# A change to a kernel

A Trainium2 kernel in raw Bass. Each change is traced through the code before it is run; then its result is given, and at the end why.

## The inputs

From the reference program:

~~~python
kernel_name = 'mk_adaln_d1_jaxref_r2_58bae6'
_drawn_inputs = setup_inputs
def setup_inputs(seed: int=0):
    np.random.seed(seed)
    _w = jnp.asarray
    def _L0_attn_setup():
        import jax, jax.numpy as jnp
        import numpy as np
        B, T, D, H = (4, 512, 512, 16)
        key = jax.random.key(seed)
        ks = jax.random.split(key, 7)
        x = jax.random.normal(ks[0], (B, T, D), dtype=jnp.float32)
        scale = 0.02
        Wq = jax.random.normal(ks[1], (D, D), dtype=jnp.float32) * scale
        Wk = jax.random.normal(ks[2], (D, D), dtype=jnp.float32) * scale
        Wv = jax.random.normal(ks[3], (D, D), dtype=jnp.float32) * scale
        bq = jax.random.normal(ks[4], (D,), dtype=jnp.float32) * scale
        bk = jax.random.normal(ks[5], (D,), dtype=jnp.float32) * scale
        bv = jax.random.normal(ks[6], (D,), dtype=jnp.float32) * scale
        temperature = jnp.ones((H, 1, 1), dtype=jnp.float32)
        return {'x': x, 'Wq': Wq, 'bq': bq, 'Wk': Wk, 'bk': bk, 'Wv': Wv, 'bv': bv, 'temperature': temperature}
    _L0_attn_in = _L0_attn_setup()
    def _L0_ffn_setup():
        import jax, jax.numpy as jnp
        import numpy as np
        CAPACITY_FACTOR = 0.5
        key = jax.random.key(seed)
        ks = jax.random.split(key, 5)
        B, S, D, F = (4, 2048, 512, 2048)
        scale_in = 1.0 / np.sqrt(D)
        scale_ff = 1.0 / np.sqrt(F)
        return {'hidden_states': jax.random.normal(ks[0], (B, S, D), dtype=jnp.float32), 'w_router': jax.random.normal(ks[1], (D,), dtype=jnp.float32) * scale_in, 'W1': jax.random.normal(ks[2], (D, F), dtype=jnp.float32) * scale_in, 'b1': jnp.zeros((F,), dtype=jnp.float32), 'W2': jax.random.normal(ks[3], (F, D), dtype=jnp.float32) * scale_ff, 'b2': jnp.zeros((D,), dtype=jnp.float32)}
    _L0_ffn_in = _L0_ffn_setup()
    _L0_c = _w((lambda *s: np.random.randn(*s).astype(np.float32) * 0.05)(8, 512))
    _L0_wmod = _w((lambda *s: np.random.randn(*s).astype(np.float32) * 0.05)(512, 6 * 512) * 512 ** (-0.5))
    _d = {'L0_attn_x': _L0_attn_in['x'], 'L0_attn_Wq': _L0_attn_in['Wq'], 'L0_attn_bq': _L0_attn_in['bq'], 'L0_attn_Wk': _L0_attn_in['Wk'], 'L0_attn_bk': _L0_attn_in['bk'], 'L0_attn_Wv': _L0_attn_in['Wv'], 'L0_attn_bv': _L0_attn_in['bv'], 'L0_attn_temperature': _L0_attn_in['temperature'], 'L0_ffn_w_router': _L0_ffn_in['w_router'], 'L0_ffn_W1': _L0_ffn_in['W1'], 'L0_ffn_b1': _L0_ffn_in['b1'], 'L0_ffn_W2': _L0_ffn_in['W2'], 'L0_ffn_b2': _L0_ffn_in['b2'], 'L0_c': _L0_c, 'L0_wmod': _L0_wmod}
    _x0 = _d['L0_attn_x']
    _d['L0_attn_x'] = jax.random.normal(jax.random.fold_in(jax.random.key(seed), 1), (8, 1024, 512), dtype=_x0.dtype)
    del _x0
    return _d
def setup_inputs(seed=0):
    import zlib
    import numpy as np
    out = dict(_drawn_inputs(seed))
    spreads = {'L0_attn_temperature': (1.0, 0.6), 'L0_ffn_b1': (0.0, 0.8), 'L0_ffn_b2': (0.0, 0.711)}
    factors = {'L0_attn_Wq': 6.634,
     'L0_attn_bq': 8.0,
     'L0_attn_Wk': 7.442,
     'L0_attn_bk': 8.0,
     'L0_attn_Wv': 7.631,
     'L0_attn_bv': 8.0}
    for name, (base, spread) in spreads.items():
        noise = np.random.default_rng([zlib.crc32(name.encode()), seed]).standard_normal(out[name].shape)
        drawn = base * np.exp(spread * noise) if base else spread * noise
        out[name] = jnp.asarray(drawn.astype(out[name].dtype))
    for name, factor in factors.items():
        out[name] = (out[name] * factor).astype(out[name].dtype)
    return out
~~~

## The kernel

This version passes the check below. Parts that the changes do not touch are left out, as marked.

~~~python
from contextlib import ExitStack
import concourse.bass as bass
from concourse import mybir
P = 128
B, T, D = 8, 1024, 512
H = 16
DH = D // H
F = 2048
KEEP = T // 2
CC = D // P
FC = F // P
HG = P // DH
TG = HG * DH * 2
SUBS = 2
PAIRS = SUBS * (T // P)
GB = T // TG
NG = B * GB
NQ = T // P
WS = 64.0
# ... lines 20 to 23 left out
GATE_MIN = 0.25
# ... lines 25 to 35 left out
        def sb(name, shape, dt=F32):
            return ctx.enter_context(nc.sbuf_tensor(name, shape, dt))
        def sem(name):
            return ctx.enter_context(nc.semaphore(name))
# ... lines 40 to 42 left out
        self.earlier = sb("earlier", [P, P], BF16)
# ... lines 44 to 49 left out
        self.before = sb("before", [P, TB])
# ... lines 51 to 79 left out
def find_slots(nc, dve, r, tokens_b, count):
# ... lines 81 to 88 left out
    nc.vector.scalar_tensor_tensor(out=r.slot[:], in0=r.rank[:], scalar=r.first[:, 0:1], in1=r.drop[:],
                                   op0=ALU.add, op1=ALU.add).then_inc(r.s_slot, 1)
    nc.vector.tensor_scalar(r.first[:], r.first[:], float(KEEP), None, ALU.add).then_inc(r.s_rank, 1)
# ... lines 92 to 96 left out
def block_phases(nc, x, w_qkv, b_qkv, temperature, w_router, w_ffn, c, w_mod, out, h_rows, mod_rows, sel_rows, score_rows, r):
    scores = r.scores
    Wq, Wk, Wv = w_qkv
    bq, bk, bv = b_qkv
    W1, b1, W2, b2 = w_ffn
# ... lines 102 to 106 left out
    with ExitStack() as ctx:
        def sb(name, shape, dt):
            return ctx.enter_context(nc.sbuf_tensor(name, shape, dt))
        def pb(name, shape):
            return ctx.enter_context(nc.psum_tensor(name, shape, F32))
        def sem(name):
            return ctx.enter_context(nc.semaphore(name))
        W_LEN, H_LEN, S_LEN, KV_LEN = 2 * CC * D, 2 * CC * 2 * P, 2 * HG * 2 * D, 4 * D
        room1 = sb("room1", [P, 2 * CC * F], F16)
        room2 = sb("room2", [P, 2 * FC * D], F16)
        room3 = sb("room3", [P, 2, CC, D], F32)
        assert 3 * W_LEN + 2 * H_LEN == 2 * CC * F and S_LEN + 4 * KV_LEN == 2 * FC * D
        wq16, wk16, wv16 = (room1[:, i * W_LEN:(i + 1) * W_LEN].rearrange("p (z c n) -> p z c n", z=2, c=CC) for i in range(3))
        ident = sb("ident", [P, P], F32)
        bq_col = sb("bq_col", [P, CC], F32)
# ... lines 122 to 127 stand in the diff
        mod_now = sb("mod_now", [P, 2 * CC], F32)
        rows = sb("rows", [P, 4, D], F32)
        minus_half = sb("minus_half", [P, 2], F32)
        warm = sb("warm", [P, 1], F32)
        xt = [room3[:, (i + 1) // 2, 2 * ((i + 1) % 2):2 * ((i + 1) % 2) + 2, :] for i in range(3)] + [sb("xt3", [P, SUBS, D], F32)]
        xhat = room3[:, 0, 0:2, :]
        stats1 = sb("stats1", [P, SUBS, 6], F32)
        mv1 = sb("mv1", [P, SUBS, 2], F32)
        var1 = sb("var1", [P, SUBS], F32)
        nmean1 = sb("nmean1", [P, SUBS], F32)
        rstd1 = sb("rstd1", [P, SUBS], F32)
        hT16 = [room1[:, 3 * W_LEN + i * H_LEN:3 * W_LEN + (i + 1) * H_LEN].rearrange("p (a c n) -> p a c n", a=2, c=CC) for i in range(2)]
        k16, v16 = (room2[:, S_LEN + i * KV_LEN:S_LEN + (i + 1) * KV_LEN].rearrange("p (a n) -> p a n", a=2) for i in range(2))
        hT32 = room2[:, S_LEN + 2 * KV_LEN:S_LEN + 3 * KV_LEN].bitcast(F32).rearrange("p (c n) -> p c n", c=CC)
        kv32 = [room2[:, S_LEN + 3 * KV_LEN + i * 2 * D:S_LEN + 3 * KV_LEN + (i + 1) * 2 * D].bitcast(F32) for i in range(2)]
        stacks = [room2[:, 0:S_LEN].rearrange("p (k h n) -> p k h n", k=2, h=HG), sb("stacks1", [P, 2, HG, 2 * D], F16)]
        qT = [sb(f"qT{i}", [P, CC, 2 * P], F32) for i in range(2)]
        qn = sb("qn", [P, 2, 2, 2, DH], F32)
# ... lines 146 to 149 left out
        x2 = [sb(f"x2_{i}", [P, SUBS, D], F32) for i in range(2)]
        stats2 = sb("stats2", [P, SUBS, 6], F32)
        mv2 = sb("mv2", [P, SUBS, 2], F32)
        var2 = sb("var2", [P, SUBS], F32)
        nmean2 = sb("nmean2", [P, SUBS], F32)
        rstd2 = sb("rstd2", [P, SUBS], F32)
# ... lines 156 to 166 stand in the diff
        w1_16 = room1[:].rearrange("p (z c n) -> p z c n", z=2, c=CC)
        w2_16 = room2[:].rearrange("p (z f n) -> p z f n", z=2, f=FC)
        stage = room3
        b1_col = sb("b1_col", [P, FC], F32)
# ... lines 171 to 174 left out
        f_hi0 = qT[0][:].rearrange("p c n -> p (c n)").bitcast(F16).rearrange("p (c n) -> p c n", c=CC)
# ... lines 176 to 178 left out
        hs = [k_bias[:], late[:, 2 * CC * KEEP:].bitcast(F32).rearrange("p (k n) -> p k n", k=KT)]
# ... lines 180 to 190 left out
        s_b = sem("s_b")
# ... lines 192 to 208 left out
        acc_out = sem("acc_out")
        y_gb = sem("y_gb")
        y_w = sem("y_w")
# ... lines 212 to 217 stand in the diff
        s_x = [sem(f"s_x{i}") for i in range(4)]
        s_ga = sem("s_ga")
        s_rows = sem("s_rows")
        s_modst = sem("s_modst")
        s_stk = [[[sem(f"s_stk{k}{i}{s}") for s in range(SUBS)] for i in range(2)] for k in range(2)]
        s_st = [sem(f"s_st{i}") for i in range(2)]
        s_id = sem("s_id")
        s_idle = sem("s_idle")
        s_const = sem("s_const")
# ... lines 227 to 243 stand in the diff
        s_bn1 = sem("s_bn1")
        s_agg1 = sem("s_agg1")
        s_var1 = sem("s_var1")
        s_r1 = sem("s_r1")
        s_xhat = sem("s_xhat")
# ... lines 249 to 251 left out
        s_ht = sem("s_ht")
        kv_pe = sem("kv_pe")
        kv_evac = sem("kv_evac")
# ... lines 255 to 258 left out
        q_evac = sem("q_evac")
# ... lines 260 to 265 left out
        acc_free = sem("acc_free")
# ... lines 267 to 276 left out
        wm_stage = [probs[:, 2 * j:2 * j + 2, :].rearrange("p a (b n) -> p (a b) n", n=D) for j in range(4)]
        wm_stage += [stacks[1][:, j].bitcast(F32).rearrange("p a n -> p (a n)").rearrange("p (c n) -> p c n", c=CC) for j in range(2)]
        w_stage = [stacks[0][:, j].bitcast(F32).rearrange("p a n -> p (a n)").rearrange("p (c n) -> p c n", c=CC) for j in range(2)]
        w_stage += [hbuf[:].rearrange("p a b n -> p (a b) n")]
        bk_stage = kv32[1]
# ... lines 282 to 308 left out
            for par in range(2):
                body(B // 2 - 1, par, False, par == 1, True)
        def n_of(bb, par, per, off):
# ... lines 312 to 319 stand in the diff
                sp.sem_inc(s_st[i], 16)
            sp.dma_start(c_sb[:], c).then_inc(s_c, 16)
            def load_x(i, n):
                for h2 in range(2):
# ... lines 324 to 356 stand in the diff
            def store_rows(n, par):
                for h2 in range(2):
                    for t in range(2):
# ... lines 360 to 370 stand in the diff
            def store_scores(k):
                with nc.allow_non_contiguous_dma(reason="4 byte scores, a few thousand in all"):
                    sp.dma_start(score_rows[k].rearrange("(t p) -> p t", p=P), scores[:, bass.ds(k * TB + 2, TB)]).then_inc(s_sc, 16)
            def load_scores(bat):
                sp.dma_start(r.srow[:], score_rows[bat].partition_broadcast(P)).then_inc(r.s_srow, 16)
            def load_kept(bb, par):
                with nc.allow_non_contiguous_dma(reason="number and weight of 512 tokens"):
                    sp.wait_ge(r.s_sel, n_of(bb, par, 16 * TB, 16 * TB))
                    sp.dma_start(kept[:, par], sel_b[bb * 2 + par]).then_inc(s_kept[par], 16)
            def load_weights(j):
                k = j // 2
                if j % 2 == 0:
                    src = W1[:, k * D:(k + 1) * D].rearrange("(c p) n -> p c n", p=P)
                else:
                    src = W2[k * 4 * P:(k + 1) * 4 * P, :].rearrange("(k p) n -> p k n", p=P)
                if j >= 2:
                    sp.wait_ge(w_lo, j - 1)
                sp.dma_start(stage[:, j % 2], src).then_inc(s_stage[j], 16)
            def body(b, last):
# ... lines 390 to 392 left out
                for g in range(GB):
                    if g == 0:
                        sp.wait_ge(acc_free, b * (GB * SUBS) + 2)
                        sp.dma_start(rows[:, 0, :], mod_rows[b, 0].partition_broadcast(P)).then_inc(s_ga, 16)
# ... lines 397 to 437 left out
            def ffn(bb, par, first, last, peeled):
                sp.wait_ge(y_done, n_of(bb, par, KT, 0) + 1)
                sp.dma_start(gb_row[:, par], mod_rows[bb * 2 + par, 3].partition_broadcast(P)).then_inc(s_gb[par], 16)
# ... lines 441 to 451 left out
        def _(pe):
            def scores_of(b, g, p, h2):
                v = ring_at(p, h2)
                hq, i = 2 * (p // NQ) + h2, p % NQ
                pe.wait_ge(slot_free, freed(b, g, v))
                for half in range(2):
                    mm = nc.tensor.matmul(slot(g, v)[:, half * D:(half + 1) * D],
# ... lines 459 to 479 stand in the diff
                        yield
                mm.then_inc(q_pe, 1)
            def transposes(dst):
                for cc in range(CC):
                    for s in range(SUBS):
                        mm = nc.tensor.transpose(dst[:, (cc * SUBS + s) * P:(cc * SUBS + s + 1) * P],
                                                 xhat[:, s, cc * P:(cc + 1) * P], ident[:])
                mm.then_inc(t_pe, 1)
            def whole(piece):
                for _ in piece:
                    pass
            def products(p):
                i = p % NQ
                for h2 in range(2):
                    for half in range(2):
                        at = DH * (2 * h2 + half)
                        mm = nc.tensor.matmul(acc[at:at + DH, :], qn[:, (p // 2) % 2, p % 2, h2, :],
                                              probs[:, (2 * p + h2) % PROBS, half * D:(half + 1) * D],
# ... lines 498 to 546 stand in the diff
                    pe.wait_ge(s_gh[par], bb * (16 * KT) + 16 * KT)
                for kt in range(KT):
                    mm = nc.tensor.transpose(dst[:, kt * P:(kt + 1) * P], hs[par][:, kt, cc * P:(cc + 1) * P], ident[:])
                mm.then_inc(ft_pe, 1)
            def body(b, last):
                for g in range(GB):
# ... lines 553 to 556 left out
                    for p in range(PAIRS):
# ... lines 558 to 562 left out
                        if p in (LAG, LAG + NQ):
                            pe.wait_ge(acc_free, b * (GB * SUBS) + g * SUBS + (p - LAG) // NQ + 2)
                        products((p - LAG) % PAIRS).then_inc(pv_done, 1)
                        scores_of(b, g, p, 1)
                        if end:
                            if p in KEPT_AT:
                                cc = KEPT_AT.index(p)
                                if cc == 0:
                                    pe.wait_ge(q_evac, 2 * NG)
# ... lines 572 to 574 left out
                        elif p < 12:
                            if p % 3 == 0:
                                if p == 0:
                                    pe.wait_ge(s_ht, b * GB + g + 2)
                                    pe.wait_ge(q_evac, n2)
# ... lines 580 to 606 left out
            def ff1(bb, par, f):
# ... lines 608 to 611 left out
                for t, (cc, a, z) in enumerate(terms):
                    mm = nc.tensor.matmul(ff[f % 2], w1_16[:, z, cc, f * P:(f + 1) * P], fT16[par][a][:, cc, :],
                                          start=(t == 0), stop=(t == len(terms) - 1))
                mm.then_inc(ff1_pe, 1)
            def ff2_of(bb, par, f):
# ... lines 617 to 621 left out
                for kt in range(KT):
                    for t, (a, z) in enumerate(((0, 0), (0, 1), (1, 0))):
                        mm = nc.tensor.matmul(ff2[kt], g16[:, f % 2, a, kt * P:(kt + 1) * P], w2_16[:, z, f, :],
                                              start=(f == 0 and t == 0), stop=(f == FC - 1 and t == 2))
                mm.then_inc(ff2_pe, 1)
            def ffn(bb, par, first, last, peeled):
# ... lines 628 to 630 left out
                for f in range(FC):
# ... lines 632 to 634 left out
                    if not last and f >= FC - CC:
                        cc, nb, npar = f - (FC - CC), bb + (par == 1), 1 - par
                        if first and cc == 1:
                            pe.wait_ge(acc_free, 2 * NG + 1)
# ... lines 639 to 641 left out
                ff2_of(bb, par, FC - 1)
            batches(pe, ffn)
        @block.scalar
# ... lines 645 to 657 stand in the diff
                for cc in range(CC):
                    a = nc.scalar.activation(hT32[:, cc, :].rearrange("q (t h d) -> q h t d", t=2, h=HG),
# ... lines 660 to 670 stand in the diff
                u = 2 * p + h2
                act.wait_ge(max_done, unit_no(b, g, u))
                if h2 == 0:
                    act.wait_ge(pv_done, pair_no(b, g, p))
                nc.scalar.activation(probs[:, u % PROBS, :], slot(g, ring_at(p, h2)), ACT.Exp,
                                     bias=nmax[:, u % PROBS:u % PROBS + 1],
# ... lines 677 to 690 stand in the diff
                if j % 2 == 0:
                    dst = w1_16[:, 0, :, k * D:(k + 1) * D]
                else:
                    dst = w2_16[:, 0, 4 * k:4 * (k + 1), :]
                nc.scalar.activation(dst, stage[:, j % 2], ACT.Identity, scale=WS).then_inc(w_hi, 1)
            def kept_high(bb, par, cc, src):
                act.wait_ge(ft_pe, n_of(bb, par, CC, cc + 1))
                nc.scalar.activation(fT16[par][0][:, cc, :], src, ACT.Identity).then_inc(ft_hi, 1)
            def body(b, last):
                for g in range(GB):
# ... lines 701 to 703 left out
                    for p in range(PAIRS):
# ... lines 705 to 709 left out
                        if last and g == 1 and p == 0:
                            act.wait_ge(s_dot, 2 * (NG - 3))
                            nc.scalar.activation(r.e_neg[:, 0:LAST * TB], scores[:, 2:2 + LAST * TB], ACT.Exp, scale=-1.0).then_inc(s_exps, 1)
# ... lines 713 to 735 left out
            def ffn(bb, par, first, last, peeled):
                for f in range(FC):
                    act.wait_ge(g_split, n_of(bb, par, FC, f + 1))
                    act.wait_ge(ff1_pe, n_of(bb, par, FC, f + 1))
                    nc.scalar.activation(g32[:, f % 2, :], ff[f % 2], ACT.Gelu_apprx_tanh, bias=b1_col[:, f:f + 1],
                                         scale=1.0 / WS).then_inc(gelu_done, 1)
# ... lines 742 to 747 left out
                    if first and f == 6:
                        act.wait_ge(s_dot, 2 * NG + 2)
                        nc.scalar.activation(r.e_neg[:, LAST * TB:], scores[:, 2 + LAST * TB:], ACT.Exp, scale=-1.0).then_inc(s_exps, 1)
# ... lines 751 to 759 left out
            act.wait_ge(s_b, 16)
            batches(act, ffn)
        @block.vector
        def _(dve):
# ... lines 764 to 770 left out
            dve.sem_inc(g_split, 2)
            nc.vector.memset(rsum[:], 1.0)
            nc.vector.memset(qT[1][:], 0.0)
# ... lines 774 to 786 stand in the diff
            def stats_of_x(buf, s, loads):
                dve.wait_ge(s_x[buf], loads)
                nc.vector.bn_stats(stats1[:, s, :], xt[buf][:, s, :]).then_inc(s_bn1, 1)
            def aggregate(count):
                wait_alone(s_bn1, count * 2)
                for s in range(SUBS):
                    st = nc.vector.bn_aggr(mv1[:, s, :], stats1[:, s, :])
                st.then_inc(s_agg1, 1)
# ... lines 795 to 848 stand in the diff
                                               accum_out=scores[:, bass.ds(b * (2 * GB) + 2 * g + s, 1)]).then_inc(s_dot, 1)
            def gated(b, g, s):
# ... lines 851 to 853 left out
                nc.vector.tensor_tensor(x2[g % 2][:, s, :], acc[:], rows[:, 0, :], ALU.mult).then_inc(acc_free, 1)
            def stats_of_x2(b, g, s):
                dve.wait_ge(x2_done, b * GB + g + 1)
                nc.vector.bn_stats(stats2[:, s, :], x2[(g + 1) % 2][:, s, :]).then_inc(s_bn2, 1)
            def aggregate2(b, g):
                wait_alone(s_bn2, b * (2 * GB) + 2 * (g + 1))
                for s in range(SUBS):
                    st = nc.vector.bn_aggr(mv2[:, s, :], stats2[:, s, :])
                st.then_inc(s_agg2, 1)
            def q_over_sums(b, g, quad):
# ... lines 864 to 866 left out
                nc.vector.reciprocal(rinv[:, par, :], rsum[:, par, :]).then_inc(inv_done, 1)
                if quad == 0:
                    dve.wait_ge(q_evac, b * (2 * GB) + 2 * (g + 1))
                dve.wait_ge(inv_done, b * (GB * PAIRS // 2) + g * (PAIRS // 2) + quad + 2)
                at = (i // CC) * P + s * 2 * DH
                nc.vector.tensor_tensor(
                    qn[:, par], qT[g % 2][:, i % CC:i % CC + 2, at:at + 2 * DH].rearrange("p c (h j) -> p c h j", j=DH),
                    rinv[:, par, :].rearrange("p (c h) -> p c h", c=2).unsqueeze(3).broadcast_to([P, 2, 2, DH]),
                    ALU.mult).then_inc(qn_done, 1)
            dve.wait_ge(s_xhat, 2)
# ... lines 877 to 882 stand in the diff
                dve.wait_ge(s_exps, count)
                nc.vector.tensor_scalar(r.e_neg[:, part], r.e_neg[:, part], 1.0, None, ALU.add).then_inc(s_tok, 1)
                dve.wait_ge(s_tok, 2 * count)
                nc.vector.reciprocal(r.tokens[:, part, 1], r.e_neg[:, part]).then_inc(s_tok, 1)
            def low_part(j):
                k = j // 2
                dve.wait_ge(w_hi, j + 1)
                if j % 2 == 0:
                    hi, lo = (w1_16[:, z, :, k * D:(k + 1) * D] for z in range(2))
                else:
                    hi, lo = (w2_16[:, z, 4 * k:4 * (k + 1), :] for z in range(2))
                nc.vector.scalar_tensor_tensor(out=lo, in0=stage[:, j % 2], scalar=WS, in1=hi, op0=ALU.mult,
# ... lines 895 to 898 left out
            def kept_low(bb, par, cc, src):
                dve.wait_ge(ft_hi, n_of(bb, par, CC, cc + 1))
                nc.vector.tensor_tensor(fT16[par][1][:, cc, :], src, fT16[par][0][:, cc, :], ALU.subtract).then_inc(ft_lo, 1)
# ... lines 902 to 1052 left out
        def _(pool):
# ... lines 1054 to 1061 left out
            for j in range(P // DH):
# ... lines 1063 to 1065 left out
                part = r.earlier[rows_j].rearrange("q (h t d) -> q h t d", h=2, t=2)
# ... lines 1067 to 1076 left out
            def normed(dst, src, mv, var, nmean, rstd, s_agg, s_var, s_r, s_out, count):
                wait_alone(s_agg, count)
                nc.gpsimd.tensor_scalar(nmean[:], mv[:, :, 0], -1.0, None, ALU.mult)
                nc.gpsimd.tensor_scalar(var[:], mv[:, :, 1], EPS, None, ALU.add).then_inc(s_var, 1)
# ... lines 1081 to 1086 left out
            def split_hT(par, count, evacuated):
                wait_alone(*evacuated)
                nc.gpsimd.tensor_scalar(hT16[par][:, 0], hT32[:], 1.0, 1.0, ALU.mult, ALU.mult).then_inc(s_hi, 1)
                pool.wait_ge(s_hi, count)
                nc.gpsimd.tensor_tensor(hT16[par][:, 1], hT32[:], hT16[par][:, 0], ALU.subtract).then_inc(s_ht, 1)
            def split_kv(g, kk, count):
                dst = (k16, v16)[kk // 2][:, :, (kk % 2) * D:(kk % 2 + 1) * D]
                row = k_bias[:, g, :] if kk < 2 else v_bias[:]
                pool.wait_ge(kv_evac, count)
                nc.gpsimd.tensor_tensor(kv32[kk % 2][:], kv32[kk % 2][:], row, ALU.add).then_inc(kv_bias, 1)
                wait_alone(kv_bias, count)
                nc.gpsimd.tensor_scalar(dst[:, 0], kv32[kk % 2][:], 1.0, 1.0, ALU.mult, ALU.mult).then_inc(kv_hi, 1)
                pool.wait_ge(kv_hi, count)
                nc.gpsimd.tensor_tensor(dst[:, 1], kv32[kk % 2][:], dst[:, 0], ALU.subtract).then_inc(kv_split, 1)
            def normed_x(i, count):
                normed(xhat, xt[i], mv1, var1, nmean1, rstd1, s_agg1, s_var1, s_r1, s_xhat, count)
# ... lines 1103 to 1112 stand in the diff
                x2_b = x2[(g + 1) % 2]
                pool.wait_ge(acc_free, b * (GB * SUBS) + g * SUBS + 2)
                nc.gpsimd.tensor_tensor(x2_b[:], x2_b[:], xt[(g + 3) % 4][:], ALU.add).then_inc(x2_done, 1)
            def normed_before(b, g):
                par = (g + 1) % 2
                pool.wait_ge(s_st[par], b * (128 * GB // 2) + 128 * (g // 2) + 16)
                normed(hbuf[:, par], x2[par], mv2, var2, nmean2, rstd2, s_agg2, s_var2, s_r2, s_xh2, b * GB + g + 1)
            def times_row(dst, a, row, op, done):
                nc.gpsimd.tensor_tensor(dst, a, rows[:, row:row + 1, :].broadcast_to([P, SUBS, D]), op).then_inc(s_hm, 1)
                pool.wait_ge(s_hm, done)
            def h_times(b, g):
                h = hbuf[:, (g + 1) % 2]
# ... lines 1125 to 1134 left out
            def base_plus(b, g):
                par = (g + 1) % 2
                nc.gpsimd.tensor_tensor(base[:, par], base[:, par], x2[par][:], ALU.add).then_inc(post_done, 1)
            def behind_qn(b, g, j):
                wait_alone(qn_done, b * (GB * PAIRS // 2) + g * (PAIRS // 2) + j + 2)
            pool.wait_ge(s_modst, 16)
# ... lines 1141 to 1232 left out
def bass_adaln_block(nc, x, Wq, bq, Wk, bk, Wv, bv, temperature, w_router, W1, b1, W2, b2, c, wmod, out):
    h_rows = nc.dram_tensor("h_rows", (B * T, D), F32, kind="Internal").ap()
    mod_rows = nc.dram_tensor("mod_rows", (B, 4, D), F32, kind="Internal").ap()
# ... lines 1236 to 1258 left out
~~~

## The check

Each version is built for the chip and then run in the instruction-level simulator with its race detector on. The run must end, and the outputs must be finite and agree with the reference within bounds. A version can fail by a data race, a semaphore race, a deadlock, NaN or inf, wrong values, a read of memory that it has not written, or a refusal by the build. The simulator fills memory that was never written with NaN and refuses most reads of bytes that still belong to an earlier tile.

## Change 1, to the kernel above

~~~diff
--- before.py
+++ after.py
@@ -122,6 +122,7 @@
         k_bias = sb("k_bias", [P, GB, D], F32)
         v_bias = sb("v_bias", [P, D], F32)
         router_row = sb("router_row", [P, D], F32)
+        temp_all = sb("temp_all", [P, H], F32)
         temp_col = sb("temp_col", [P, GB], F32)
         tempw_col = sb("tempw_col", [P, GB], F32)
         mod_table = sb("mod_table", [P, B + 1, 2 * CC], F32)
@@ -156,11 +157,13 @@
         hbuf = sb("hbuf", [P, 2, SUBS, D], F32)
         base = sb("base", [P, 2, SUBS, D], F32)
         dot_out = sb("dot_out", [P, 2, D], BF16)
-        c_sb, c_e = x2[0][0:B, 0], x2[0][0:B, 1]
+        c_sb = x2[0][0:B, 0]
+        c_exp = sb("c_exp", [P, CC, B], F32)
         cT = sb("cT", [P, CC, B], F32)
-        mod_b = base[0:B].rearrange("b i p d -> b (i p) d")
-        mod_t = qT[0][0:B].rearrange("b (i c) n -> b i (c n)", i=2)
-        sign, size = hbuf[0:B, 0, 0], hbuf[0:B, 0, 1]
+        mod_c = sb("mod_c", [P, CC, B, 4], F32)
+        sign = sb("sign", [P, CC, B], F32)
+        size = sb("size", [P, CC, B], F32)
+        mod_b = base[0:4 * B, 0, 0]
         acc = pb("acc", [P, D])
         sc = pb("sc", [P, SLOTS, 2 * D])
         pj = pb("pj", [P, D])
@@ -212,6 +215,7 @@
         y_done = sem("y_done")
         s_out = [sem(f"s_out{i}") for i in range(2)]
         s_c = sem("s_c")
+        s_bk = sem("s_bk")
         s_in = sem("s_in")
         s_w = [sem(f"s_w{i}") for i in range(3)]
         s_wm = [sem(f"s_wm{i}") for i in range(6)]
@@ -227,17 +231,16 @@
         s_v = sem("s_v")
         s_wsplit = sem("s_wsplit")
         s_ce = sem("s_ce")
-        s_silu = sem("s_silu")
         s_ct = sem("s_ct")
         s_ctc = sem("s_ctc")
         s_mod = sem("s_mod")
-        s_modc = sem("s_modc")
+        s_modg = sem("s_modg")
         s_modv = sem("s_modv")
-        s_mt = sem("s_mt")
         s_zero = sem("s_zero")
         s_sc = sem("s_sc")
         s_exps = sem("s_exps")
         s_tok = sem("s_tok")
+        s_temp = sem("s_temp")
         s_bias = sem("s_bias")
         s_table = sem("s_table")
         s_now = sem("s_now")
@@ -312,8 +315,10 @@
             return bb * (2 * per) + (per * par + off)
         def only(per, off):
             return off
-        def mod_bank(j):
-            return sc[0:B, j // 2, (j % 2) * D:(j % 2 + 1) * D]
+        mod_cols = sc[:, 0, 0:6 * CC * B].rearrange("p (j c b) -> p j c b", j=6, c=CC)
+        mod_rows_ps = sc[0:4 * B, 1, 0:D]
+        kv_first = [pj[:], sc[:, 1, 0:D], sc[:, 1, D:2 * D], acc[:]]
+        q_first = [pj[:], acc[:]]
         @block.sync
         def _(sp):
             for i in range(2):
@@ -324,33 +329,32 @@
                     for t in range(2):
                         at = DH * (2 * h2 + t)
                         sp.dma_start(xt[i][at:at + DH], x_g[n, h2, t]).then_inc(s_x[i], 16)
-            load_x(0, 0)
             def stage_mod(j):
                 m = MOD_ORDER[j]
                 sp.dma_start(wm_stage[j], w_mod[:, m * D:(m + 1) * D].rearrange("(c p) n -> p c n", p=P)).then_inc(s_wm[j], 16)
+            def stage_w(k, w):
+                sp.dma_start(w_stage[k], w.rearrange("(c p) n -> p c n", p=P)).then_inc(s_w[k], 16)
+            load_x(0, 0)
             stage_mod(0)
             stage_mod(1)
-            for k, w in enumerate((Wk, Wv)):
-                sp.dma_start(w_stage[k], w.rearrange("(c p) n -> p c n", p=P)).then_inc(s_w[k], 16)
-            sp.dma_start(bk_stage, bk.partition_broadcast(P)).then_inc(s_in, 16)
+            sp.dma_start(bk_stage, bk.partition_broadcast(P)).then_inc(s_bk, 16)
+            sp.dma_start(temp_all[:], temperature.rearrange("h a b -> (h a b)").partition_broadcast(P)).then_inc(s_bk, 16)
+            stage_w(0, Wk)
+            load_x(1, 1)
+            stage_mod(2)
+            stage_w(1, Wv)
             sp.dma_start(v_bias[:], bv.partition_broadcast(P)).then_inc(s_in, 16)
-            sp.dma_start(router_row[:], w_router.partition_broadcast(P)).then_inc(s_in, 16)
-            with nc.allow_non_contiguous_dma(reason="512 biases and 16 temperatures, once"):
+            with nc.allow_non_contiguous_dma(reason="512 biases, once"):
                 sp.dma_start(bq_col[:], bq.rearrange("(c p) -> p c", p=P)).then_inc(s_in, 16)
-                sp.dma_start(b1_col[:], b1.rearrange("(f p) -> p f", p=P)).then_inc(s_b, 16)
-                t_hq = temperature.rearrange("(g q) a b -> q (g a b)", q=HG)
-                for hq in range(HG):
-                    sp.dma_start(temp_col[DH * hq:DH * (hq + 1), :], t_hq[hq].partition_broadcast(DH)).then_inc(s_in, 16)
-            stage_mod(2)
-            sp.dma_start(w_stage[2], Wq.rearrange("(c p) n -> p c n", p=P)).then_inc(s_w[2], 16)
-            load_x(1, 1)
+            stage_w(2, Wq)
+            load_x(2, 2)
             for j in range(3, 6):
                 stage_mod(j)
-            load_x(2, 2)
-            def replicate(m_par, k, split_count):
+            sp.dma_start(router_row[:], w_router.partition_broadcast(P)).then_inc(s_in, 16)
+            def replicate(m_par, k, split_count, heads=range(HG)):
                 src, parts = ((k16, (0, 0, 1, 1)), (v16, (0, 1, 0, 1)))[k]
                 sp.wait_ge(kv_split, split_count)
-                for hq in range(HG):
+                for hq in heads:
                     for blk in range(P // DH):
                         sp.dma_start(stacks[m_par][DH * blk:DH * (blk + 1), k, hq, :],
                                      src[DH * hq:DH * (hq + 1), parts[blk], :]).then_inc(s_stk[k][m_par][hq // 2], 16)
@@ -360,11 +364,14 @@
                         at = DH * (2 * h2 + t)
                         sp.dma_start(h_g[n, h2, t], hbuf[at:at + DH, par]).then_inc(s_st[par], 16)
                         sp.dma_start(out_g[n, h2, t], base[at:at + DH, par]).then_inc(s_st[par], 16)
-            sp.wait_ge(s_wsplit, 6)
-            replicate(0, 0, 2)
-            replicate(0, 1, 4)
+            sp.wait_ge(s_wsplit, 4)
+            for heads in (range(0, HG // 2), range(HG // 2, HG)):
+                replicate(0, 0, 2, heads)
+                replicate(0, 1, 4, heads)
             sp.wait_ge(s_modv, 1)
-            sp.dma_start(mod_rows, mod_b).then_inc(s_modst, 16)
+            sp.dma_start(mod_rows.rearrange("b r n -> (b r) n"), mod_b).then_inc(s_modst, 16)
+            with nc.allow_non_contiguous_dma(reason="2048 biases, once"):
+                sp.dma_start(b1_col[:], b1.rearrange("(f p) -> p f", p=P)).then_inc(s_b, 16)
             sp.wait_ge(s_modst, 16)
             def number(e):
                 return e if isinstance(e, int) else sp.snap(e)
@@ -459,21 +466,21 @@
                                           stacks[g % 2][:, 0, hq, i * P:(i + 1) * P],
                                           stacks[g % 2][:, 1, hq, half * D:(half + 1) * D], start=True, stop=True)
                 mm.then_inc(score_pe, 1)
-            def kv_slice(par, kk):
+            def kv_slice(par, kk, dst=pj[:]):
                 w, p = (wk16, wv16)[kk // 2], kk % 2
                 terms = [(cc, a, z) for cc in range(CC) for a, z in ((0, 0), (1, 0), (0, 1))]
                 for t, (cc, a, z) in enumerate(terms):
-                    mm = nc.tensor.matmul(pj[:], hT16[par][:, a, cc, p * P:(p + 1) * P], w[:, z, cc, :],
+                    mm = nc.tensor.matmul(dst, hT16[par][:, a, cc, p * P:(p + 1) * P], w[:, z, cc, :],
                                           start=(t == 0), stop=(t == len(terms) - 1))
                     if t in (3, 7):
                         yield
                 mm.then_inc(kv_pe, 1)
-            def q_slice(par, s):
+            def q_slice(par, s, dst=pj[:]):
                 for ci in range(2):
                     co = 2 * s + ci
                     terms = [(cc, a, z) for cc in range(CC) for a, z in ((0, 0), (1, 0), (0, 1))]
                     for t, (cc, a, z) in enumerate(terms):
-                        mm = nc.tensor.matmul(pj[:, ci * 2 * P:(ci + 1) * 2 * P],
+                        mm = nc.tensor.matmul(dst[:, ci * 2 * P:(ci + 1) * 2 * P],
                                               wq16[:, z, cc, co * P:(co + 1) * P], hT16[par][:, a, cc, :],
                                               start=(t == 0), stop=(t == len(terms) - 1))
                     if ci == 0:
@@ -498,49 +505,51 @@
                                               start=(i == 0), stop=(i == NQ - 1))
                 return mm
             pe.wait_ge(s_id, 2)
-            pe.wait_ge(s_silu, 1)
+            pe.wait_ge(s_c, 16)
             for cc in range(CC):
-                mm = nc.tensor.transpose(pj[:, cc * B:(cc + 1) * B], c_e[:, cc * P:(cc + 1) * P], ident[0:B, 0:B])
+                mm = nc.tensor.transpose(pj[:, cc * B:(cc + 1) * B], c_sb[:, cc * P:(cc + 1) * P], ident[0:B, 0:B])
             mm.then_inc(s_ct, 1)
-            pe.wait_ge(s_ctc, 1)
             def modulate(j):
                 pe.wait_ge(s_wm[j], 16)
                 for cc in range(CC):
-                    mm = nc.tensor.matmul(mod_bank(j % 4), cT[:, cc, :], wm_stage[j][:, cc, :], start=(cc == 0), stop=(cc == CC - 1))
+                    for ci in range(CC):
+                        mm = nc.tensor.matmul(mod_cols[:, j, cc], wm_stage[j][:, ci, cc * P:(cc + 1) * P], cT[:, ci, :],
+                                              start=(ci == 0), stop=(ci == CC - 1))
                 mm.then_inc(s_mod, 1)
+            def keys_or_values(kk):
+                if kk % 2 == 0:
+                    pe.wait_ge(s_wsplit, 2 + kk)
+                whole(kv_slice(0, kk, kv_first[kk]))
+            pe.wait_ge(s_ctc, 1)
             modulate(0)
             modulate(1)
-            pe.wait_ge(s_mt, 1)
-            for k in range(2 * CC):
-                src = mod_t[:, k // CC, (k % CC) * P:(k % CC + 1) * P]
-                mm = nc.tensor.transpose(pj[:, k * B:(k + 1) * B], src, ident[0:B, 0:B])
-            mm.then_inc(s_ct, 1)
             pe.wait_ge(s_xhat, 1)
             transposes(sc[:, 2, :])
+            pe.wait_ge(s_ht, 1)
+            keys_or_values(0)
+            keys_or_values(1)
+            pe.wait_ge(s_table, 1)
             modulate(2)
-            pe.wait_ge(s_ht, 1)
-            pe.wait_ge(s_table, 1)
-            for kk in range(4):
-                if kk % 2 == 0:
-                    pe.wait_ge(s_wsplit, 2 + kk)
-                if kk >= 1:
-                    pe.wait_ge(kv_evac, kk)
-                whole(kv_slice(0, kk))
-                if kk < 3:
-                    modulate(3 + kk)
+            keys_or_values(2)
+            pe.wait_ge(acc_free, 1)
+            keys_or_values(3)
             pe.wait_ge(t_evac, 1)
             pe.wait_ge(s_xhat, 2)
             transposes(sc[:, 2, :])
+            for j in range(3, 6):
+                modulate(j)
             pe.wait_ge(kv_evac, 4)
             pe.wait_ge(s_wsplit, 6)
-            whole(q_slice(0, 0))
-            pe.wait_ge(q_evac, 1)
-            whole(q_slice(0, 1))
+            whole(q_slice(0, 0, q_first[0]))
+            pe.wait_ge(s_v, 10)
+            for cc in range(CC):
+                mm = nc.tensor.transpose(mod_rows_ps[:, cc * P:(cc + 1) * P], mod_c[:, cc].rearrange("p b r -> p (b r)"), ident[:])
+            mm.then_inc(s_ct, 1)
+            whole(q_slice(0, 1, q_first[1]))
             pe.wait_ge(q_evac, 2)
             pe.wait_ge(t_evac, 2)
-            pe.wait_ge(s_modc, 1)
+            pe.wait_ge(s_modv, 1)
             pe.wait_ge(qn_done, 1)
-            pe.wait_ge(acc_free, 1)
             products(NQ)
             def transpose_kept(bb, par, cc, dst):
                 if cc == 0:
@@ -645,13 +654,13 @@
         def _(act):
             act.wait_ge(s_const, 1)
             nc.scalar.activation(warm[:], warm[:], ACT.Exp).then_inc(slot_free, SLOTS)
-            act.wait_ge(s_c, 16)
-            nc.scalar.activation(c_e[:], c_sb[:], ACT.Exp, scale=-1.0).then_inc(s_ce, 1)
-            def evac_kv(g, kk, count, free):
+            act.wait_ge(s_ct, 1)
+            nc.scalar.activation(c_exp[:], pj[:, 0:CC * B].rearrange("p (c b) -> p c b", c=CC), ACT.Exp, scale=-1.0).then_inc(s_ce, 1)
+            def evac_kv(g, kk, count, free, src=pj[:]):
                 act.wait_ge(kv_pe, count)
                 if free is not None:
                     act.wait_ge(kv_split, free)
-                nc.scalar.activation(kv32[kk % 2][:], pj[:], ACT.Identity,
+                nc.scalar.activation(kv32[kk % 2][:], src, ACT.Identity,
                                      scale=tempw_col[:, g:g + 1] if kk < 2 else 1.0 / WS).then_inc(kv_evac, 1)
             def evac_t(src, count):
                 act.wait_ge(t_pe, count)
@@ -660,11 +669,11 @@
                                              src[:, cc * 2 * P:(cc + 1) * 2 * P].rearrange("q (h t d) -> q h t d", t=2, h=HG),
                                              ACT.Identity, bias=mod_now[:, CC + cc:CC + cc + 1], scale=mod_now[:, cc:cc + 1])
                 return a
-            def evac_q(par, s, count):
+            def evac_q(par, s, count, src=pj[:]):
                 act.wait_ge(q_pe, count)
                 for ci in range(2):
                     cc = 2 * s + ci
-                    a = nc.scalar.activation(qT[par][:, cc, :], pj[:, ci * 2 * P:(ci + 1) * 2 * P], ACT.Identity,
+                    a = nc.scalar.activation(qT[par][:, cc, :], src[:, ci * 2 * P:(ci + 1) * 2 * P], ACT.Identity,
                                              bias=bq_col[:, cc:cc + 1], scale=1.0 / WS)
                 a.then_inc(q_evac, 1)
             def exp_unit(b, g, p, h2, entries=1):
@@ -677,14 +686,14 @@
                                      accum_out=rsum[:, (u // 4) % 2, u % 4:u % 4 + 1]).then_inc(slot_free, entries)
             act.wait_ge(s_now, 1)
             evac_t(sc[:, 2, :], 1).then_inc(t_evac, 1)
-            act.wait_ge(s_in, 8 * 16)
             act.wait_ge(s_bias, 2)
             for kk in range(4):
-                evac_kv(0, kk, kk + 1, kk - 1 if kk >= 2 else None)
+                evac_kv(0, kk, kk + 1, kk - 1 if kk >= 2 else None, kv_first[kk])
             act.wait_ge(s_ht, 1)
             evac_t(sc[:, 2, :], 2).then_inc(t_evac, 1)
-            evac_q(0, 0, 1)
-            evac_q(0, 1, 2)
+            act.wait_ge(s_in, 3 * 16)
+            for i in range(2):
+                evac_q(0, i, i + 1, q_first[i])
             def high_part(j):
                 k = j // 2
                 act.wait_ge(s_stage[j], 16)
@@ -774,13 +783,11 @@
             nc.vector.memset(qn[:], 0.0).then_inc(qn_done, 1)
             nc.vector.memset(acc[:], 0.0).then_inc(acc_free, 1)
             dve.wait_ge(s_ce, 1)
-            nc.vector.tensor_scalar(mod_t[:, 0, :], c_e[:], 1.0, None, ALU.add).then_inc(s_v, 1)
+            nc.vector.tensor_scalar(c_exp[:], c_exp[:], 1.0, None, ALU.add).then_inc(s_v, 1)
             dve.wait_ge(s_v, 1)
-            nc.vector.reciprocal(mod_t[:, 1, :], mod_t[:, 0, :]).then_inc(s_v, 1)
+            nc.vector.reciprocal(c_exp[:], c_exp[:]).then_inc(s_v, 1)
             dve.wait_ge(s_v, 2)
-            nc.vector.tensor_tensor(c_e[:], c_sb[:], mod_t[:, 1, :], ALU.mult).then_inc(s_silu, 1)
-            dve.wait_ge(s_ct, 1)
-            nc.vector.tensor_copy(cT[:], pj[:, 0:CC * B].rearrange("p (c b) -> p c b", b=B)).then_inc(s_ctc, 1)
+            nc.vector.tensor_tensor(cT[:], pj[:, 0:CC * B].rearrange("p (c b) -> p c b", c=CC), c_exp[:], ALU.mult).then_inc(s_ctc, 1)
             def wait_alone(s, count):
                 dve.wait_ge(s, count)
                 dve.sem_inc(s_idle, 1)
@@ -795,54 +802,62 @@
             for s in range(SUBS):
                 stats_of_x(0, s, 64)
             aggregate(1)
-            dve.wait_ge(s_mod, 1)
-            nc.vector.tensor_scalar(mod_t[:, 0, :], mod_bank(0), 1.0, None, ALU.add)
             dve.wait_ge(s_mod, 2)
-            nc.vector.tensor_copy(mod_t[:, 1, :], mod_bank(1)).then_inc(s_mt, 1)
-            dve.wait_ge(s_ct, 2)
-            tab = pj[:, 0:2 * CC * B].rearrange("p (k b) -> p b k", b=B)
-            nc.vector.tensor_copy(mod_table[:, B, :], tab[:, B - 1, :])
-            nc.vector.tensor_copy(mod_now[:], tab[:, 0, :]).then_inc(s_now, 1)
-            nc.vector.tensor_copy(mod_table[:, 0:B, :], tab).then_inc(s_table, 1)
-            for k, (w16, st) in enumerate(zip((wk16, wv16, wq16), w_stage)):
+            for j, add in ((0, 1.0), (1, 0.0)):
+                last = nc.vector.tensor_scalar(mod_now[:, j * CC:(j + 1) * CC], mod_cols[:, j, :, 0], add, None, ALU.add)
+            last.then_inc(s_now, 1)
+            for j, add in ((0, 1.0), (1, 0.0)):
+                part = slice(j * CC, (j + 1) * CC)
+                nc.vector.tensor_scalar(mod_table[:, B, part], mod_cols[:, j, :, B - 1], add, None, ALU.add)
+                last = nc.vector.tensor_scalar(mod_table[:, 0:B, part].rearrange("p b c -> p c b"), mod_cols[:, j], add, None, ALU.add)
+            last.then_inc(s_table, 1)
+            def split_w(k, w16):
                 dve.wait_ge(s_w[k], 16)
-                nc.vector.tensor_scalar(w16[:, 0], st, WS, None, ALU.mult).then_inc(s_wsplit, 1)
+                nc.vector.tensor_scalar(w16[:, 0], w_stage[k], WS, None, ALU.mult).then_inc(s_wsplit, 1)
                 dve.wait_ge(s_wsplit, 2 * k + 1)
-                nc.vector.scalar_tensor_tensor(out=w16[:, 1], in0=st, scalar=WS, in1=w16[:, 0],
+                nc.vector.scalar_tensor_tensor(out=w16[:, 1], in0=w_stage[k], scalar=WS, in1=w16[:, 0],
                                                op0=ALU.mult, op1=ALU.subtract).then_inc(s_wsplit, 1)
-                if k == 0:
-                    dve.wait_ge(s_in, 8 * 16)
-                    nc.vector.tensor_scalar(tempw_col[:], temp_col[:], 1.0 / WS, None, ALU.mult).then_inc(s_bias, 1)
-                    for g in range(GB):
-                        last = nc.vector.tensor_scalar(k_bias[:, g, :], bk_stage, temp_col[:, g:g + 1], None, ALU.mult)
-                    last.then_inc(s_bias, 1)
+            split_w(0, wk16)
+            dve.wait_ge(s_bk, 2 * 16)
+            for hq in range(HG):
+                part = slice(DH * hq, DH * (hq + 1))
+                last = nc.vector.tensor_copy(temp_col[part], temp_all[part].rearrange("p (g q) -> p q g", q=HG)[:, hq])
+            last.then_inc(s_temp, 1)
+            dve.wait_ge(s_temp, 1)
+            nc.vector.tensor_scalar(tempw_col[:], temp_col[:], 1.0 / WS, None, ALU.mult).then_inc(s_bias, 1)
+            for g in range(GB):
+                last = nc.vector.tensor_scalar(k_bias[:, g, :], bk_stage, temp_col[:, g:g + 1], None, ALU.mult)
+            last.then_inc(s_bias, 1)
+            dve.wait_ge(s_xhat, 1)
+            for s in range(SUBS):
+                stats_of_x(1, s, 64)
+            aggregate(2)
+            split_w(1, wv16)
+            split_w(2, wq16)
             def row_max(b, g, p, h2):
                 u = 2 * p + h2
                 dve.wait_ge(score_pe, unit_no(b, g, u))
                 nc.vector.tensor_reduce(nmax[:, u % PROBS:u % PROBS + 1], slot(g, ring_at(p, h2)), AX.X, ALU.max,
                                         negate=True).then_inc(max_done, 1)
-            dve.wait_ge(s_xhat, 1)
-            for s in range(SUBS):
-                stats_of_x(1, s, 64)
-            aggregate(2)
-            for k, (row, add) in enumerate(((0, 0.0), (2, 0.0), (1, 1.0), (3, 0.0))):
-                dve.wait_ge(s_mod, k + 3)
-                last = nc.vector.tensor_scalar(mod_b[:, row, :], mod_bank((k + 2) % 4), add, None, ALU.add)
-            last.then_inc(s_modc, 1)
-            dve.wait_ge(s_modc, 1)
+            dve.wait_ge(s_mod, 6)
+            for j, row, add in ((2, 0, 0.0), (3, 2, 0.0), (4, 1, 1.0), (5, 3, 0.0)):
+                last = nc.vector.tensor_scalar(mod_c[:, :, :, row], mod_cols[:, j], add, None, ALU.add)
+            last.then_inc(s_modg, 1)
+            dve.wait_ge(s_modg, 1)
             v = 2
             for row in (0, 3):
-                gate = mod_b[:, row, :]
-                nc.vector.tensor_scalar(sign, gate, 0.0, 2.0, ALU.is_ge, ALU.mult).then_inc(s_v, 1)
-                nc.vector.scalar_tensor_tensor(out=size, in0=gate, scalar=-1.0, in1=gate, op0=ALU.mult, op1=ALU.max).then_inc(s_v, 1)
+                gate = mod_c[:, :, :, row]
+                nc.vector.tensor_scalar(sign[:], gate, 0.0, 2.0, ALU.is_ge, ALU.mult).then_inc(s_v, 1)
+                nc.vector.scalar_tensor_tensor(out=size[:], in0=gate, scalar=-1.0, in1=gate, op0=ALU.mult, op1=ALU.max).then_inc(s_v, 1)
                 dve.wait_ge(s_v, v + 2)
-                nc.vector.tensor_scalar(sign, sign, -1.0, None, ALU.add).then_inc(s_v, 1)
+                nc.vector.tensor_scalar(sign[:], sign[:], -1.0, None, ALU.add).then_inc(s_v, 1)
                 dve.wait_ge(s_v, v + 3)
-                nc.vector.scalar_tensor_tensor(out=gate, in0=size, scalar=GATE_MIN, in1=sign,
+                nc.vector.scalar_tensor_tensor(out=gate, in0=size[:], scalar=GATE_MIN, in1=sign[:],
                                                op0=ALU.max, op1=ALU.mult).then_inc(s_v, 1)
                 dve.wait_ge(s_v, v + 4)
                 v += 4
-            nc.vector.tensor_copy(size, sign).then_inc(s_modv, 1)
+            dve.wait_ge(s_ct, 2)
+            nc.vector.tensor_copy(mod_b, mod_rows_ps).then_inc(s_modv, 1)
             def dot_router(s, b, g):
                 nc.vector.scalar_tensor_tensor(out=dot_out[:, s], in0=hbuf[:, (g + 1) % 2, s, :], scalar=1.0, in1=router_row[:],
                                                op0=ALU.mult, op1=ALU.mult,
@@ -877,6 +892,7 @@
             for s in range(SUBS):
                 stats_of_x(2, s, 64)
             aggregate(3)
+            dve.wait_ge(s_in, 3 * 16)
             dve.wait_ge(r.s_const, 2)
             nc.vector.tensor_copy(r.tokens[:, :, 0], r.tok_i[:]).then_inc(s_tok, 1)
             def weights(part, count):
@@ -1103,10 +1119,11 @@
             normed_x(0, 1)
             split_hT(0, 1, (t_evac, 1))
             pool.wait_ge(t_pe, 1)
-            pool.wait_ge(s_wsplit, 6)
             normed_x(1, 2)
             pool.wait_ge(s_bias, 2)
             for kk in range(4):
+                if kk == 2:
+                    pool.wait_ge(s_in, 3 * 16)
                 split_kv(0, kk, kk + 1)
             split_hT(1, 2, (t_evac, 2))
             def residual(b, g):
~~~

### Trace

1. The diff, in order.
 - Buffers: adds `temp_all`, `c_exp`, `mod_c`, `sign` and `size` of their own. `c_sb` stays on `x2[0]`, and `mod_b` becomes `base[0:32, 0, 0]`.
 - Semaphores: adds `s_bk`, `s_modg`, `s_temp`; drops `s_silu`, `s_modc`, `s_mt`.
 - PSUM: `mod_cols` in `sc` slot 0, `mod_rows_ps` in slot 1, and `kv_first` / `q_first` over `pj`, slot 1 and `acc`.
 - SP: load order, `s_in` down to three DMAs, replication after `s_wsplit` 4 by halves, `b1_col` later.
 - PE: transposed modulation, with the first k/v/q slices spread over banks.
 - ACT: exp from `pj`; `src` arguments.
 - DVE: silu, tables, temperature layout, weight split order, gates.
 - Pool: drops its `s_wsplit` 6 wait, adds `s_in` 48 at `kk == 2`.

2. Silu. PE waits `s_c` 16 and transposes `c_sb` into `pj[:, 0:32]` (`s_ct` 1). ACT waits `s_ct` 1 and writes exp(-c) to `c_exp` (`s_ce`). DVE adds 1 (`s_v` 1), takes the reciprocal (`s_v` 2), then multiplies by `pj` into `cT` (`s_ctc`). Each dependent DVE step has a wait. The product has one PSUM input, which the Trainium skill allows (PSUM page). Do ACT and DVE meet in bank `pj`? No, `dve.wait_ge(s_ce, 1)` separates them. PE next writes `pj` in k slice 0, after `pe.wait_ge(s_ctc, 1)`.

3. Modulation shapes. `wm_stage[j][:, ci, cc*P:(cc+1)*P]` is K=128, M=128; `cT[:, ci, :]` is K=128, N=8; the output `mod_cols[:, j, cc]` is [128, 8]. This is element cc*128+p of part j for batch b. 6*4*8 = 192 fp32 is 768 bytes, inside one bank. Every group starts with `start=(ci == 0)`, which clears the bank's bits. Does that damage earlier groups? No group is open when another starts, and data is not cleared, so finished columns stay.

4. Tables. DVE waits `s_mod` 2. `mod_now[:, 0:4]` gets part 0 plus 1 and `mod_now[:, 4:8]` gets part 1, matching `scale=mod_now[:, cc]` and `bias=mod_now[:, CC + cc]`. Entry B gets batch 7, and 0:B gets all batches through `"p b c -> p c b"`, both sides [128, 4, 8]. Could `modulate(2)` write slot 0's bank during those reads? `pe.wait_ge(s_table, 1)` stands before it, and `s_table` rides on the last read. `modulate(3)` to `(5)` come before DVE's next read, which waits `s_mod` 6.

5. Temperature. `s_bk` takes two DMAs and is waited at 32, the full sum. `temp_all` viewed `p (g q) -> p q g` at `hq` gives `temperature[4g+hq]` on partitions 32hq..32hq+31, the mapping of the removed DMAs. Four copies write all 128 rows, then `s_temp` 1 is waited before `temp_col` is read. `bk_stage` is `kv32[1]`; ACT's slice 1 overwrites it only after `act.wait_ge(s_bias, 2)`.

6. `s_in`. The increments are `v_bias`, `bq_col`, `router_row`: 48. Waits of 48 precede `evac_q` (ACT), `split_kv` kk 2 (Pool), and the DVE work behind `stats_of_x(2)`. `router_row` is issued last, but no SP wait stands before it, so it always arrives. A printed wait of 128 does not remain.

7. First k/v slices. PE writes slice 0 to `pj`, 1 to slot 1 bank 0, 2 to slot 1 bank 1, 3 to `acc`. ACT reads each after `kv_pe` 1..4. Does ACT reading slice k share a bank with PE writing k+1? All four are different banks. `acc` was zeroed by DVE; `pe.wait_ge(acc_free, 1)` now precedes slice 3. `kv32` reuse: kk 2 waits `kv_split` 1, kk 3 waits 2.

8. First q slices. `pe.wait_ge(kv_evac, 4)` frees `pj`, slot 1 and `acc`. q 0 goes to `pj`, the row transposes to slot 1 bank 0, q 1 to `acc`. `evac_q(0, i, i + 1, q_first[i])` reads the same ones. Is the zeroed `acc` needed later? `products(NQ)` has i = 0, so `start=True`, on all four 32-partition strips and all 512 columns, with `qn` zero: it rewrites zeros after `q_evac` 2. `probs` there is finite, being wm staging or other written data as before; the exact ring length is left out.

9. Gates. After `s_mod` 6, four writes fill rows 0, 2, 1, 3 of `mod_c` from parts 2, 3, 4 (plus 1) and 5, as before. `s_modg` is waited. `s_v` stands at 2; row 0 raises it to 4, 5, 6 and row 3 to 8, 9, 10, each waited. PE waits `s_v` 10, so it reads finished rows; rows 1 and 2 are ordered before through `s_modg`.

10. Row transposes. `mod_c[:, cc]` as [128, 32] with `ident[:]` gives [32, 128] at columns cc*128, partition 4b+r. `mod_rows.rearrange("b r n -> (b r) n")` has the same order. DVE waits `s_ct` 2, copies to `mod_b`, `s_modv` 1; SP stores it. Pool's later work on `base` is behind `pool.wait_ge(s_modst, 16)`. An early initialisation of `base`, if any, is left out; it would have met the old `mod_b` too, though that used only partitions 0..7.

11. SP replication. `stacks[0]` holds `w_stage[0]` and `w_stage[1]`; their last reads are splits 0 and 1, ended by `s_wsplit` 4. `w_stage[2]` is `hbuf`, not touched by replication. The counts per `s_stk` are 2 heads by 4 blocks by 16 = 128, unchanged, since heads 0..1 and 2..3 each go wholly to one semaphore. `stacks[1]` and its wm staging are reused only behind `s_modst`, hence after modulation.

12. Pool without `s_wsplit` 6. `normed_x(1, 2)` writes `xhat`, guarded by `t_pe` 1, and reads `mv1` after `s_agg1` 2. DVE rewrites `mv1` only after `s_xhat` 1. Does Pool now write something a split reads? `hT16` lies above `3 * W_LEN`, `k16`/`v16` above `S_LEN`, and `hbuf` is written only after `s_modst`, which follows split 2 through `s_modv`. Closed.

13. Cycle check. DVE reaches `s_now` from PE `modulate(1)`, which needs only `s_ctc` and loads. ACT then gives `t_evac` 1, Pool `s_ht` 1, PE slices 0 and 1. DVE's `s_xhat` 1 needs only `s_agg1` 1. Pool's `s_agg1` 2 comes from DVE before splits 1 and 2, which need loads. PE `s_xhat` 2 needs `t_pe` 1. ACT's second `evac_t` needs `t_pe` 2 and `s_ht` 1. PE at `s_v` 10 needs DVE past `s_mod` 6, already given; DVE at `s_ct` 2 needs only PE's transposes. No cycle.

14. Hand-over to the body. PE waits `q_evac` 2, `t_evac` 2, `s_modv` 1. Those end ACT's reads of `pj`, `acc` and slot 2, and DVE's of slots 0 and 1, before scores. `b1_col` is issued after `s_modv`, and ACT waits `s_b` 16 before its FFN. Semaphores: three added, three removed. SBUF grows by 64+128+512+128+128 = 960 bytes per partition before padding; the total cannot be formed.

15. Weighing. No fault was found. The riskiest new access is the k/v and q use of `acc` and slot 1; `pe.wait_ge(acc_free, 1)`, `pe.wait_ge(kv_evac, 4)` and `pe.wait_ge(q_evac, 2)` close it. The remaining doubt is in left-out waits and SBUF room. The forecast is that it passes.

Verdict before the run: it passes the check (chance of passing: 87 in 100).

### Result

The version passed the check. It also gave the right result on a Trainium2 chip.

## Why change 1 passed

A near version failed with a data race:

~~~text
PsumBankConflict: PSUM bank conflict (core 0): DVE READ(sc) and the earlier PE WRITE(sc) both use PSUM bank 1, partitions 0-31, and nothing orders them: the earlier instruction is PE instruction #29 and engine DVE is only synchronized with PE instructions through #20.
Prior Instruction I-845 :  PE Matmult out=[dt.float32@sc_set+48:[[3072, 128], [1, 8]]] in=[dt.float32@cT_set:[[32, 128], [1, 8]], dt.float32@probs_set+2304:[[8192, 128], [1, 128]]] start_tensor_calc=True stop_tensor_calc=False tile_size=(128, 128) tile_position=(0, 0) 
[cut]
~~~

From that version to this one:

~~~diff
--- before.py
+++ after.py
@@ -529,4 +529,5 @@
             keys_or_values(0)
             keys_or_values(1)
+            pe.wait_ge(s_table, 1)
             modulate(2)
             keys_or_values(2)
@@ -802,6 +803,6 @@
                 stats_of_x(0, s, 64)
             aggregate(1)
+            dve.wait_ge(s_mod, 2)
             for j, add in ((0, 1.0), (1, 0.0)):
-                dve.wait_ge(s_mod, j + 1)
                 last = nc.vector.tensor_scalar(mod_now[:, j * CC:(j + 1) * CC], mod_cols[:, j, :, 0], add, None, ALU.add)
             last.then_inc(s_now, 1)
@@ -839,6 +840,6 @@
                 nc.vector.tensor_reduce(nmax[:, u % PROBS:u % PROBS + 1], slot(g, ring_at(p, h2)), AX.X, ALU.max,
                                         negate=True).then_inc(max_done, 1)
+            dve.wait_ge(s_mod, 6)
             for j, row, add in ((2, 0, 0.0), (3, 2, 0.0), (4, 1, 1.0), (5, 3, 0.0)):
-                dve.wait_ge(s_mod, j + 1)
                 last = nc.vector.tensor_scalar(mod_c[:, :, :, row], mod_cols[:, j], add, None, ALU.add)
             last.then_inc(s_modg, 1)
~~~

The place most easily broken is slot 0 of `sc`. `mod_cols` puts all six modulation parts in one PSUM bank, so PE may still write one part while DVE reads another.

The near version shows it. DVE waited `dve.wait_ge(s_mod, j + 1)`, so part 0 was read once `modulate(0)` was done. The 4 transposes and 16 matmuls of `modulate(0)` make 20 PE instructions, matching "synchronized with PE instructions through #20". The next part's third column group starts at 20 + 8 + 1 = #29. The write at `sc_set+48` agrees: 1\*32 + 2\*8 = 48, so part 1, `cc` 2, `ci` 0. DVE's read of part 0 touches other columns of the same bank and is unordered with it.

Here `dve.wait_ge(s_mod, 2)` ends both parts before any read. `pe.wait_ge(s_table, 1)` holds `modulate(2)` until the last table read, and `dve.wait_ge(s_mod, 6)` comes before the four `mod_c` copies. The near version's later copies against later parts carry the same hazard; likely, as its message names only one pair.

The rule is in the Trainium skill's PSUM page and in the message: two engines on one bank and quadrant need an order, whatever the columns.

The trace in hindsight. The forecast was right. Step 4 decided it: `s_mod` 2 before the table reads, `s_mod` 6 before the next read. It did not say why a wait of 1 for part 0 would fail, and step 15 ranked `acc` and slot 1 as riskiest although the near version broke in slot 0. Step 8 guessed that `probs` is finite, step 10 left open an early initialisation of `base`, and step 14 left the SBUF total unformed; the pass settles the build's space and shows no fault from the other two.

To carry over. When several matmul results are packed into one PSUM bank, check that every read by another engine waits for all writes already free to run in that bank, and that the next write waits for the last read, even when the columns are disjoint.
